# A change to a kernel

A Trainium2 kernel in raw Bass. Each change is traced through the code before it is run; then its result is given, and at the end why.

## The inputs

From the reference program:

~~~python
kernel_name = 'mk_flamingo_gated_d1_seqx_r4_ff72a6'
~~~

The reference program's inputs, by name, type and shape:

~~~text
x: float32 [4, 512, 512]
ctx_1024: float32 [4, 512, 256]
g_xattn: float32 [1]
g_ffn: float32 [1]
L0_xattn_Wq: float32 [128, 256]
L0_xattn_bq: float32 [128]
L0_xattn_Wk: float32 [128, 256]
L0_xattn_bk: float32 [128]
L0_ffn_gate_w: float32 [8, 512]
L0_ffn_router_bias: float32 [8]
L0_ffn_W1: float32 [8, 512, 352]
L0_ffn_W3: float32 [8, 512, 352]
L0_ffn_W2: float32 [8, 352, 512]
L0_ffn_sw1: float32 [704, 512]
L0_ffn_sw3: float32 [704, 512]
L0_ffn_sw2: float32 [512, 704]
~~~

## The kernel

This version passes the check below. Parts that the changes do not touch are left out, as marked.

~~~python
from contextlib import ExitStack
import concourse.bass as bass
from concourse import mybir
P = 128
B, L, D = 4, 512, 512
C, DQ = 256, 128
E, F = 8, 352
KC = D // P
CC = C // P
TB = L // P
TT = B * TB
FCH = [128, 128, 96]
W13, W2C = KC * 2 * F, len(FCH) * D
WC = W13 + W2C
PIECES = [(0, W13 // 2), (W13 // 2, W13 // 2), (W13, W2C)]
PARTS = 8
PART = 2 * WC // PARTS
RAW = 3 * W2C
RING = 3
TAG = 1 + E
XW = D + TAG
RT = (2 * TT * P + E * (P - 1)) // P
EPS = 1e-5
ORDER = """N0 N1 Q0 Q1 U0 L0 L1 X0 E0 U1 V0 E1 D0 X1 N2 D1 A0 W0 L2 U2 V1 E2 A1 X2 N3 D2 W1 L3 E3 U3 V2 A2 D3
X3 W2 A3 U4 V3 M0 X4 M1 W3 U5 V4 M2 X5 R0 R1 M3 W4 T0 T1 U6 V5 X6 W5 G0 G1 R2 R3 U7 V6 X7 T2 T3 W6 V7
W7 G2 G3""".split()
Y0 = TT + TB
YACC = Y0 + 1
F32, F32R = mybir.dt.float32, mybir.dt.float32r
I32, U32 = mybir.dt.int32, mybir.dt.uint32
ALU = mybir.AluOpType
ACT = mybir.ActivationFunctionType
AX = mybir.AxisListType.X
def flamingo_kernel(nc, x, ctxT, wqk, bqk, gwT, rbias, gates, wall, out, xn_dram, xs_dram):
    x_t = x.rearrange("b (t p) d -> p b t d", p=P)
    out_b = out[0:TT * P].rearrange("(b t p) d -> p b t d", p=P, t=TB)
    xn_t = xn_dram.rearrange("(t p) d -> t p d", p=P)
    xs_t = xs_dram.rearrange("(t p) d -> t p d", p=P)
    with ExitStack() as es:
        def sem(name):
            return es.enter_context(nc.semaphore(name))
        place = {"at": (nc.sbuf_base + 31) // 32 * 32}
        def sb(name, shape, dt, at=None):
            n = 4
            for s in shape[1:]:
                n *= s
            off = place["at"] if at is None else at
            t = nc.alloc_sbuf_tensor_at(name, shape, dt, offset=off)
            if at is None:
                place["at"] += (n + 31) // 32 * 32
            return t
        acc = sb("acc", [P, TT * D], F32)
        ident = sb("ident", [P, P], F32)
        gw_f = sb("gw_f", [P, KC * E], F32)
# ... lines 55 to 115 left out
        ctx_f = sb("ctx_f", [P, CC * L], F32)
        rows = sb("rows", [P, 2, D], F32)
        blank = sb("blank", [P, XW], F32)
        assert place["at"] <= 229376, place["at"]
        place["at"] = arena
        xs = sb("xs", [P, 2, D], F32)
        xT_h = sb("xT_h", [P, KC, P], F32R)
        xT_l = sb("xT_l", [P, KC, P], F32R)
        xd_at = place["at"]
        xd = sb("xd", [P, 4, XW], F32)
        score = sb("score", [P, TT, E], F32)
        sel = sb("sel", [P, TT, E], F32)
        top8 = sb("top8", [P, TT, 8], F32)
        idx8 = sb("idx8", [P, TT, 8], U32)
        idxf = sb("idxf", [P, TT, 2], F32)
        one_hot = [sb(f"one_hot{k}", [P, TT, E], F32) for k in range(2)]
        mask = sb("mask", [P, TT * E], F32R)
        ones = sb("ones", [P, P], F32R)
        tmp = sb("tmp", [P, TT, E], F32)
        cnt = sb("cnt", [P, TT, E], F32)
        pre = [sb(f"pre{k}", [P, TT, E], F32) for k in range(2)]
        wsum = sb("wsum", [P, TT], F32)
        ntile = sb("ntile", [P, E], F32)
        first = sb("first", [P, E], F32)
        first_r = sb("first_r", [P, E], F32)
        slot_f = sb("slot_f", [P, TT], F32)
        slot = sb("slot", [P, 2, TT], U32)
        passed = sb("passed", [P, RT + 1, E - 1], F32)
        tile_f = sb("tile_f", [P, 4, RT + 1], F32)
        tile_tab = sb("tile_tab", [P, 3, RT + 1], I32)
        IN_RING, SPLIT, COLUMN = range(3)
        load_tab = sb("load_tab", [P, 3, RT + 2], I32)
        LOAD, INTO, FOLLOWING = range(3)
        assert place["at"] <= 229376, place["at"]
        place["at"] = xd_at
        ysb = sb("ysb", [P, 2, D], F32)
        bank = [es.enter_context(nc.psum_tensor(f"bank{i}", [P, 512], F32)) for i in range(8)]
        s_const = sem("s_const")
        s_pool_c = sem("s_pool_c")
        s_zero = sem("s_zero")
        s_fill = sem("s_fill")
        s_wqk_h, s_wqk_l = sem("s_wqk_h"), sem("s_wqk_l")
        s_tanh = sem("s_tanh")
        s_x, s_ctx = sem("s_x"), sem("s_ctx")
        s_ctx_h, s_ctx_l = sem("s_ctx_h"), sem("s_ctx_l")
        s_q_ps, s_q_h, s_q_l = sem("s_q_ps"), sem("s_q_h"), sem("s_q_l")
        s_bn1, s_rstd1, s_lnx = sem("s_bn1"), sem("s_rstd1"), sem("s_lnx")
        s_lx_ps, s_lx_h, s_lx_l = sem("s_lx_ps"), sem("s_lx_h"), sem("s_lx_l")
        s_e_ps, s_max, s_exp, s_rsum, s_att = (sem(f"s_{n}") for n in ("e_ps", "max", "exp", "rsum", "att"))
        s_at_ps, s_at_h, s_at_l = sem("s_at_ps"), sem("s_at_h"), sem("s_at_l")
        s_xm_ps, s_x1 = sem("s_xm_ps"), sem("s_x1")
        s_bn2, s_rstd2, s_xn = sem("s_bn2"), sem("s_rstd2"), sem("s_xn")
        s_xn_st = [sem(f"s_xn_st{k}") for k in range(2)]
        s_xt_ps, s_xt_h, s_xt_l = sem("s_xt_ps"), sem("s_xt_h"), sem("s_xt_l")
        s_lg_ps, s_lg = sem("s_lg_ps"), sem("s_lg")
        s_dve, s_pool = sem("s_dve"), sem("s_pool")
        s_score = sem("s_score")
        s_mask, s_rank_ps, s_route, s_slot = sem("s_mask"), sem("s_rank_ps"), sem("s_route"), sem("s_slot")
        s_xd = [sem(f"s_xd{k}") for k in range(4)]
        s_sc = [sem(f"s_sc{k}") for k in range(4)]
        s_wraw = [sem(f"s_wraw{k}") for k in range(3)]
        s_whi = [sem(f"s_whi{k}") for k in range(3)]
        s_sraw = [sem(f"s_sraw{k}") for k in range(2)]
# ... lines 179 to 186 left out
        s_tag_in = [sem(f"s_tag_in{k}") for k in range(4)]
        s_out, s_added = sem("s_out"), sem("s_added")
        b_h1, b_h3, b_gT, b_y, b_xT = bank[0], bank[1], bank[2], bank[3:5], bank[5]
        b_of = {n: bank[4 + k] for k, names in enumerate((
# ... lines 191 to 193 left out
        def wait_alone(eng, semaphore, value):
            value = eng.to_reg(value)
            eng.wait_ge(s_pool_c, 2)
            eng.wait_ge(semaphore, value)
        block = es.enter_context(nc.Block())
        @block.sync
        def _(sp):
            ctx_t = ctxT.rearrange("b (c p) l -> p b c l", p=P)
            def load_ctx(b):
                dst = ctx_f[:, :].rearrange("p (o c l) -> p o c l", o=1, c=CC)
                sp.dma_start(dst, ctx_t[:, bass.ds(b, 1)]).then_inc(s_ctx, 16)
            def load_x(b):
                dst = acc[:, b * TB * D:(b + 1) * TB * D].rearrange("p (t d) -> p t d", t=TB)
                sp.dma_start(dst, x_t[:, b]).then_inc(s_x, 16)
            for k in range(2):
                sp.sem_inc(s_xn_st[k], 16)
            def store_x2(b):
                sp.wait_ge(s_yacc, YACC if isinstance(b, int) and b == B - 1 else b * TB + (TB + 1))
                sp.dma_start(out_b[:, bass.ds(b, 1)],
                             acc[:, bass.ds(b * TB * D, TB * D)].rearrange("p (o t d) -> p o t d", o=1, t=TB)).then_inc(s_out, 16)
# ... lines 214 to 223 left out
            def attention_io(b, more):
                if more:
                    sp.wait_ge(s_ctx_l, b + 1)
                    load_ctx(b + 1)
                for t in range(TB):
                    sp.wait_ge(s_xn, b * TB + (t + 1))
                    sp.dma_start(xn_t[bass.ds(b * TB + t, 1)].rearrange("o p d -> p o d"),
                                 rows[:, t % 2:t % 2 + 1, :]).then_inc(s_xn_st[t % 2], 16)
# ... lines 232 to 235 left out
            attention_io(1, True)
            with sp.Fori(2, B - 1) as b:
                attention_io(b, True)
                store_x2(b - 2)
            attention_io(B - 1, False)
            store_x2(B - 3)
            def load_xs(t, k):
                sp.dma_start(xs[:, k:k + 1, :], xs_t[bass.ds(t, 1), :, 0:D].rearrange("o p d -> p o d")).then_inc(s_xs[k], 16)
            def load_tag(t, k):
                sp.dma_start(tag[:, k:k + 1, :], xs_t[bass.ds(t, 1), :, D:XW].rearrange("o p d -> p o d")).then_inc(s_tag_in[k], 16)
            sp.wait_ge(s_xm_ps, TT)
            for k in range(2):
                sp.wait_ge(s_xn_st[k], 16 + 16 * TT // 2)
            def load_raw(e, n):
                lo, w = PIECES[n]
                sp.dma_start(raw[:, n * W2C:n * W2C + w], wall[:, bass.ds(e * WC + (2 * WC + lo), w)]).then_inc(s_wraw[n], 16)
            def load_xd(t):
                sp.dma_start(xd[:, t % 4, 0:D], xn_t[t]).then_inc(s_xd[t % 4], 16)
# ... lines 254 to 268 left out
            for t in range(2):
                load_xs(t, t)
                load_tag(t, t)
            store_x2(B - 2)
            for t in range(2, 4):
                sp.wait_ge(s_xT_ps, t - 1)
                load_xs(t, t % 2)
            store_x2(B - 1)
            for n in range(3):
                sp.wait_ge(s_wlo, 3 + n + 1)
                load_raw(2, n)
            def ahead(t, k):
                sp.wait_ge(s_xT_ps, t + 3)
                load_xs(t + 4, k % 2)
                sp.wait_ge(s_added, t * 16 + 16)
                load_tag(t + 2, (k + 2) % 4)
            def raw_following(t):
                e = sp.value_load(load_tab[0:1, FOLLOWING, bass.ds(t, 1)], min_val=0, max_val=E - 1)
                with sp.If(e > 0):
                    e = sp.value_load(load_tab[0:1, FOLLOWING, bass.ds(t, 1)], min_val=1, max_val=E - 1)
                    for n in range(3):
                        wait_alone(sp, s_wlo, e * 3)
                        load_raw(e, n)
            sp.wait_ge(s_route, 1)
            for t in range(4):
                ahead(t, t)
                if t == 1:
                    for n in range(3):
                        sp.wait_ge(s_wlo, 6 + n + 1)
                        load_raw(3, n)
                if t >= 2:
                    raw_following(t)
            with sp.Fori(1, (RT - 4) // 4) as j:
                for k in range(4):
                    ahead(j * 4 + k, k)
                    raw_following(j * 4 + k)
            for t in range((RT - 4) // 4 * 4, RT - 2):
                if t < RT - 4:
                    ahead(t, t % 4)
                else:
                    sp.wait_ge(s_added, t * 16 + 16)
                    load_tag(t + 2, (t + 2) % 4)
                raw_following(t)
            sp.wait_ge(s_added, 16 * RT + 32)
        @block.gpsimd
        def _(pool):
            gp = nc.gpsimd
            gp.memset(ident[:, :], 0.0).then_inc(s_pool_c, 1)
            gp.memset(blank[:, :], 0.0).then_inc(s_zero, 1)
            pool.wait_ge(s_pool_c, 1)
            gp.affine_select(out=ident[:, :], in_=ident[:, :], compare_op=ALU.not_equal, fill=1.0,
                             base=0, pattern=[[-1, P]], channel_multiplier=1).then_inc(s_pool_c, 1)
            gp.memset(neg_half[:, :], -0.5).then_inc(s_pool_c, 1)
            imprecise = dict(channel_multiplier=0, allow_small_or_imprecise_dtypes=True)
            gp.iota(iota_e[:, :], pattern=[[1, E]], base=0, **imprecise)
            gp.iota(iota_t[:, :], pattern=[[1, RT + 1]], base=0, **imprecise)
            gp.iota(iota_k[:, :], pattern=[[P, TT]], base=0, **imprecise)
            gp.iota(tags[:, :, 0].bitcast(I32), pattern=[[P, TT]], base=0, channel_multiplier=1)
            gp.memset(below[:, :, :], 1.0).then_inc(s_pool_c, 1)
            gp.memset(step_r[:, :], 1.0).then_inc(s_pool_c, 1)
            gp.memset(upper_f[:, :], 1.0).then_inc(s_pool_c, 1)
            pool.wait_ge(s_zero, 1)
            gp.iota(blank[:, D:D + 1].bitcast(I32), pattern=[[0, 1]], base=TT * P, channel_multiplier=1).then_inc(s_zero, 1)
            for k in range(2):
                half_k = slice(k * P // 2, (k + 1) * P // 2)
                pool.dma_start(out[TT * P + k * P // 2:TT * P + (k + 1) * P // 2], blank[half_k, 0:D]).then_inc(s_added, 16)
            pool.wait_ge(s_pool_c, 6)
            for e in range(1, E):
                if (e + 2) % RING == 0:
                    gp.memset(step_r[:, e - 1:e], 1.0 - RING)
            gp.affine_select(out=below[:, :, :], in_=below[:, :, :], compare_op=ALU.is_gt, fill=0.0,
                             base=0, pattern=[[1, E], [-1, E]], channel_multiplier=0)
            gp.affine_select(out=upper_f[:, :], in_=upper_f[:, :], compare_op=ALU.is_gt, fill=0.0,
                             base=0, pattern=[[1, P]], channel_multiplier=-1).then_inc(s_pool_c, 1)
            def context_lo(b):
                pool.wait_ge(s_ctx_h, b + 1)
                gp.tensor_tensor(ctx_l[:, :, :].rearrange("p c l -> p (c l)"), ctx_f[:, :],
                                 f(ctx_h[:, :, :].rearrange("p c l -> p (c l)")), ALU.subtract).then_inc(s_ctx_l, 1)
            def rstd_1(b):
                wait_alone(pool, s_bn1, b + 1)
                gp.tensor_scalar(ve[:, :], mv[:, :, 1], EPS, None, ALU.add).then_inc(s_pool, 1)
                gp.tensor_scalar(mv[:, :, 0], mv[:, :, 0], -1.0, None, ALU.mult).then_inc(s_pool, 1)
                pool.wait_ge(s_pool, b * 9 + 2)
                gp.tensor_tensor(rstd[:, :], ve[:, :], neg_half[:, :], ALU.pow).then_inc(s_pool, 1)
                pool.wait_ge(s_pool, b * 9 + 3)
                gp.tensor_tensor(nb[:, :], mv[:, :, 0], rstd[:, :], ALU.mult).then_inc(s_rstd1, 1)
            def rstd_2(b, t):
                two = slice(t, t + 2)
                wait_alone(pool, s_bn2, b * TB + (t + 2))
                gp.tensor_scalar(ve2[:, two], mv2[:, two, 1], EPS, None, ALU.add).then_inc(s_pool, 1)
                gp.tensor_scalar(mv2[:, two, 0], mv2[:, two, 0], -1.0, None, ALU.mult).then_inc(s_pool, 1)
                pool.wait_ge(s_pool, b * 9 + (5 + 3 * (t // 2)))
                gp.tensor_tensor(rstd2[:, two], ve2[:, two], neg_half[:, two], ALU.pow).then_inc(s_pool, 1)
                pool.wait_ge(s_pool, b * 9 + (6 + 3 * (t // 2)))
                gp.tensor_tensor(nb2[:, two], mv2[:, two, 0], rstd2[:, two], ALU.mult).then_inc(s_rstd2, 1)
            def load_part(i):
                if i >= 2:
                    pool.wait_ge(s_shared, i - 1)
                part = slice(i * PART, (i + 1) * PART)
                pool.dma_start(raw[:, i % 2 * PART:(i % 2 + 1) * PART], wall[:, part]).then_inc(s_sraw[i % 2], 16)
                pool.dma_start(ring_h[:, part], wall[:, part]).then_inc(s_shi[i % 2], 16)
            def split_part(i):
                part = slice(i * PART, (i + 1) * PART)
                pool.wait_ge(s_sraw[i % 2], 16 * (i // 2 + 1))
                pool.wait_ge(s_shi[i % 2], 16 * (i // 2 + 1))
                gp.tensor_tensor(ring_l[:, part], raw[:, i % 2 * PART:(i % 2 + 1) * PART], f(ring_h[:, part]),
                                 ALU.subtract).then_inc(s_shared, 1)
                if i + 2 < PARTS:
                    load_part(i + 2)
# ... lines 378 to 387 left out
            split_part(7)
            with pool.Fori(1, B) as b:
                context_lo(b)
                rstd_1(b)
                rstd_2(b, 0)
                rstd_2(b, 2)
            def split_weights(e, at):
                load_hi(e, at, range(3))
                for n in range(3):
                    split_piece(e, at, n)
            def load_hi(e, at, pieces):
                for n in pieces:
                    lo, w = PIECES[n]
                    pool.dma_start(ring_h[:, bass.ds(at + lo, w)], wall[:, bass.ds(e * WC + (2 * WC + lo), w)]).then_inc(s_whi[n], 16)
            def split_piece(e, at, n):
                lo, w = PIECES[n]
                wait_alone(pool, s_wraw[n], e * 16 + 16)
                wait_alone(pool, s_whi[n], e * 16 + 16)
                part = bass.ds(at + lo, w)
                gp.tensor_tensor(ring_l[:, part], raw[:, n * W2C:n * W2C + w], f(ring_h[:, part]),
                                 ALU.subtract).then_inc(s_wlo, 1)
# ... lines 409 to 416 left out
            pool.wait_ge(s_y, TT)
            split_weights(1, 0)
            pool.wait_ge(s_y, Y0)
            split_weights(2, WC)
            pool.wait_ge(s_route, 1)
            pool.wait_ge(s_out, 16 * B)
            def add_tile(t, k):
                wait_alone(pool, s_ycp, t + 3)
                wait_alone(pool, s_added, t * 16 + 32)
                pool.indirect_dma_start(out, bass.IndirectOffsetOnAxis(tag[:, k, 0:1].bitcast(U32), 0),
                                        ysb[:, k % 2, :], None, compute_op=ALU.add).then_inc(s_added, 16)
            def next_hi(t):
                e = pool.value_load(load_tab[0:1, LOAD, bass.ds(t + 2, 1)], min_val=0, max_val=E - 1)
                with pool.If(e > 0):
                    at = pool.value_load(load_tab[0:1, INTO, bass.ds(t + 2, 1)], min_val=0, max_val=(RING - 1) * WC)
                    load_hi(e, at, (0, 1))
            def next_lo(t, back, pieces):
                place = bass.ds(t + (2 - back), 1)
                e = pool.value_load(load_tab[0:1, LOAD, place], min_val=0, max_val=E - 1)
                with pool.If(e > 0):
                    e = pool.value_load(load_tab[0:1, LOAD, place], min_val=RING, max_val=E - 1)
                    at = pool.value_load(load_tab[0:1, INTO, place], min_val=0, max_val=(RING - 1) * WC)
                    if 2 not in pieces:
                        load_hi(e, at, (2,))
                    for n in pieces:
                        split_piece(e, at, n)
            def step(t, k):
                next_lo(t, 2, (2,))
                next_lo(t, 1, (0, 1))
                add_tile(t, k)
                next_hi(t)
            with pool.Fori(0, RT // 4) as j:
                for k in range(4):
                    step(j * 4 + k, k)
            for t in range(RT // 4 * 4, RT):
                if t < RT - 1:
                    next_lo(t, 2, (2,))
                if t < RT - 2:
                    next_lo(t, 1, (0, 1))
                add_tile(t, t % 4)
        @block.scalar
        def _(act):
            a = nc.scalar
            act.wait_ge(s_const, 16 * 5)
            a.activation(wqk_h[:, :, :].rearrange("p c n -> p (c n)"), wqk_f, ACT.Copy).then_inc(s_wqk_h, 1)
            a.activation(gw_h[:, :], gw_f[:, :], ACT.Copy).then_inc(s_wqk_h, 1)
            a.activation(tg[:, :], gate_in[:, :], ACT.Tanh).then_inc(s_tanh, 1)
            def copy_hi(dst, src, ready, count, done):
                act.wait_ge(ready, count)
                a.activation(dst, src, ACT.Copy).then_inc(done, 1)
            def hidden(u):
                act.wait_ge(s_h1, u + 1)
                act.wait_ge(s_g, u + 1)
                a.activation(silu[:, :], b_h1[:, 0:F], ACT.Tanh, scale=0.5).then_inc(s_th, 1)
            def gT_hi(u):
                act.wait_ge(s_gT_ps, u + 1)
                a.activation(gT_h[:, :, :].rearrange("p c n -> p (c n)")[:, 0:2 * P], b_gT[:, 0:2 * P], ACT.Copy)
                a.activation(gT_h[0:FCH[2], 2, :], b_gT[0:FCH[2], 2 * P:3 * P], ACT.Copy).then_inc(s_gT_h, 1)
            def attention(b, shared):
                def tile(t):
                    return acc[:, bass.ds(b * TB * D + t * D, D)]
                def stage_N(t):
                    if t == 0:
                        wait_alone(act, s_rstd1, b + 1)
                    if t < 2:
                        wait_alone(act, s_xn_st[t], b * 32 + 16)
                    a.activation(rows[:, t % 2, :], tile(t), ACT.Identity, bias=nb[:, t:t + 1],
                                 scale=rstd[:, t:t + 1]).then_inc(s_lnx, 1)
                def stage_Q(k):
                    act.wait_ge(s_q_ps, b * 2 + (k + 1))
                    a.activation(qk_h[:, k, :], b_of[f"Q{k}"][:, :], ACT.Identity, bias=bias_qk[:, k:k + 1]).then_inc(s_q_h, 1)
                def stage_L(t):
                    copy_hi(lnxT_h[:, :, t * P:(t + 1) * P], b_of[f"L{t}"][:, :].rearrange("p (c l) -> p c l", c=TB),
                            s_lx_ps, b * TB + (t + 1), s_lx_h)
                def stage_E(t):
                    act.wait_ge(s_max, b * TB + (t + 1))
                    a.activation(att[:, t % 2, :], b_of[f"E{t}"][:, :], ACT.Exp, bias=nmax[:, t:t + 1],
                                 accum_out=esum[:, t:t + 1]).then_inc(s_exp, 1)
                def stage_D(t):
                    act.wait_ge(s_rsum, b * TB + (t + 1))
                    a.activation(att[:, t % 2, :], att[:, t % 2, :], ACT.Copy, scale=rsum[:, t:t + 1]).then_inc(s_att, 1)
                def stage_A(t):
                    copy_hi(attT_h[:, :, t * P:(t + 1) * P], b_of[f"A{t}"][:, :].rearrange("p (c l) -> p c l", c=TB),
                            s_at_ps, b * TB + (t + 1), s_at_h)
                def stage_R(t):
                    if t % 2 == 0:
                        wait_alone(act, s_rstd2, b * 2 + (t // 2 + 1))
                    if t >= 2:
                        wait_alone(act, s_xn_st[t % 2], b * 32 + 32)
                    a.activation(rows[:, t % 2, :], tile(t), ACT.Identity, bias=nb2[:, t:t + 1],
                                 scale=rstd2[:, t:t + 1]).then_inc(s_xn, 1)
                def stage_T(t):
                    copy_hi(xTs_h[:, t, :], b_of[f"T{t}"][:, :], s_xt_ps, b * TB + (t + 1), s_xt_h)
                stages = {"N": stage_N, "Q": stage_Q, "L": stage_L, "E": stage_E, "D": stage_D, "A": stage_A,
                          "R": stage_R, "T": stage_T}
                if shared:
                    stages |= {"U": lambda q: hidden(b * 8 + (q - 8)), "V": lambda q: gT_hi(b * 8 + (q - 8))}
                act.wait_ge(s_ctx, b * 16 + 16)
                a.activation(ctx_h[:, :, :].rearrange("p c l -> p (c l)"), ctx_f[:, :], ACT.Copy).then_inc(s_ctx_h, 1)
                for name in ORDER:
                    if name[0] in stages:
                        stages[name[0]](int(name[1]))
            act.sem_inc(s_g, 1)
            act.sem_inc(s_ycp, 2)
            attention(0, False)
            with act.Fori(1, B) as b:
                attention(b, True)
            act.wait_ge(s_lg, B)
            act.wait_ge(s_xn_st[0], 16 + 16 * TT // 2)
            act.wait_ge(s_xn_st[1], 16 + 16 * TT // 2)
            act.wait_ge(s_fill, 16)
            a.activation(score[:, :, :].rearrange("p t e -> p (t e)"), logits[:, :], ACT.Sigmoid).then_inc(s_score, 1)
            u0 = 8 * (B - 1)
            hidden(u0)
            for q in range(1, 8):
                hidden(u0 + q)
                gT_hi(u0 + q - 1)
            def hidden_silu(u):
                act.wait_ge(s_h1, u + 1)
                act.wait_ge(s_g, u + 1)
                a.activation(silu[:, :], b_h1[:, 0:F], ACT.Silu).then_inc(s_silu, 1)
            def xT_hi(n):
                act.wait_ge(s_xT_ps, n + 1)
                a.activation(xT_h[:, :, :].rearrange("p c n -> p (c n)"), b_xT[:, :], ACT.Copy).then_inc(s_xT_h, 1)
            xT_hi(0)
            hidden_silu(2 * TT)
            gT_hi(2 * TT - 1)
            xT_hi(1)
            def routed(t, k, j, nxt, turn):
                if nxt:
                    hidden_silu(t + (2 * TT + 1))
                gT_hi(t + 2 * TT)
                if turn:
                    xT_hi(t + 2)
                column = act.value_load(tile_tab[0:1, COLUMN, bass.ds(t, 1)], min_val=1, max_val=E)
                wait_alone(act, s_y, t + (Y0 + 1))
                wait_alone(act, s_tag_in[k], j * 16 + 16)
                wait_alone(act, s_added, t * 16 + 16)
                a.activation(ysb[:, k % 2, :], b_y[k % 2][:, :], ACT.Copy,
                             scale=tag[:, k, bass.ds(column, 1)]).then_inc(s_ycp, 1)
            act.wait_ge(s_route, 1)
            with act.Fori(0, (RT - 2) // 4) as j:
                for k in range(4):
                    routed(j * 4 + k, k, j, True, True)
            for t in range((RT - 2) // 4 * 4, RT):
                routed(t, t % 4, t // 4, t + 1 < RT, t + 2 < RT)
        @block.vector
        def _(dve):
            v = nc.vector
            chain = {"n": 0}
            def link(ins, base=0):
                chain["n"] += 1
                ins.then_inc(s_dve, 1)
                if isinstance(base, int):
                    dve.wait_ge(s_dve, base + chain["n"])
                else:
                    wait_alone(dve, s_dve, base + chain["n"])
            dve.wait_ge(s_wqk_h, 2)
            v.tensor_tensor(wqk_l[:, :, :].rearrange("p c n -> p (c n)"), wqk_f,
                            f(wqk_h[:, :, :].rearrange("p c n -> p (c n)")), ALU.subtract).then_inc(s_wqk_l, 1)
            v.tensor_tensor(gw_l[:, :], gw_f[:, :], f(gw_h[:, :]), ALU.subtract).then_inc(s_wqk_l, 1)
            dve.wait_ge(s_tanh, 1)
            per_b = 1 + TB
            def half(u):
                dve.wait_ge(s_th, u + 1)
                v.scalar_tensor_tensor(out=silu[:, :], in0=silu[:, :], scalar=1.0, in1=b_h1[:, 0:F],
                                       op0=ALU.add, op1=ALU.mult).then_inc(s_silu, 1)
            def shared_product(u):
                dve.wait_ge(s_silu, u + 2)
                dve.wait_ge(s_h3, u + 1)
                v.scalar_tensor_tensor(out=g[:, :], in0=silu[:, :], scalar=0.5, in1=b_h3[:, 0:F],
                                       op0=ALU.mult, op1=ALU.mult).then_inc(s_g, 1)
            def gT_lo(u):
                dve.wait_ge(s_gT_h, u + 1)
                v.tensor_tensor(gT_l[:, :, :].rearrange("p c n -> p (c n)")[:, 0:2 * P], b_gT[:, 0:2 * P],
                                f(gT_h[:, :, :].rearrange("p c n -> p (c n)")[:, 0:2 * P]), ALU.subtract)
                v.tensor_tensor(gT_l[0:FCH[2], 2, :], b_gT[0:FCH[2], 2 * P:3 * P], f(gT_h[0:FCH[2], 2, :]),
                                ALU.subtract).then_inc(s_gT_l, 1)
            def add_shared(n, count, k=0):
                tile = acc[:, bass.ds(n * D, D)]
                dve.wait_ge(s_y, count + 1)
                v.scalar_tensor_tensor(out=tile, in0=b_y[k][:, :], scalar=tg[:, 1:2], in1=tile,
                                       op0=ALU.mult, op1=ALU.add).then_inc(s_yacc, 1)
            def copy_logits(b):
                dve.wait_ge(s_lg_ps, b + 1)
                v.tensor_copy(logits[:, bass.ds(b * TB * E, TB * E)], b_of["G"][:, 0:TB * E]).then_inc(s_lg, 1)
            def sub_hi(dst, src, hi, ready, count, done):
                dve.wait_ge(ready, count)
                v.tensor_tensor(dst, src, f(hi), ALU.subtract).then_inc(done, 1)
            def attention(b, shared):
                chain["n"] = 0
                base = b * per_b
                def tile(t):
                    return acc[:, bass.ds(b * TB * D + t * D, D)]
                def cols(t):
                    return slice(t * P, (t + 1) * P)
                def stage_Q(k):
                    dve.wait_ge(s_q_h, b * 2 + (k + 1))
                    v.scalar_tensor_tensor(out=qk_l[:, k, :], in0=b_of[f"Q{k}"][:, :], scalar=bias_qk[:, k:k + 1],
                                           in1=f(qk_h[:, k, :]), op0=ALU.add, op1=ALU.subtract).then_inc(s_q_l, 1)
                def stage_L(t):
                    sub_hi(lnxT_l[:, :, cols(t)], b_of[f"L{t}"][:, :].rearrange("p (c l) -> p c l", c=TB),
                           lnxT_h[:, :, cols(t)], s_lx_h, b * TB + (t + 1), s_lx_l)
                def stage_E(t):
                    dve.wait_ge(s_e_ps, b * TB + (t + 1))
                    v.tensor_reduce(nmax[:, t:t + 1], b_of[f"E{t}"][:, :], AX, ALU.max, negate=True).then_inc(s_max, 1)
                def stage_D(t):
                    dve.wait_ge(s_exp, b * TB + (t + 1))
                    v.reciprocal(rsum[:, t:t + 1], esum[:, t:t + 1]).then_inc(s_rsum, 1)
                def stage_A(t):
                    sub_hi(attT_l[:, :, cols(t)], b_of[f"A{t}"][:, :].rearrange("p (c l) -> p c l", c=TB),
                           attT_h[:, :, cols(t)], s_at_h, b * TB + (t + 1), s_at_l)
                def stage_M(t):
                    dve.wait_ge(s_xm_ps, b * TB + (t + 1))
                    v.scalar_tensor_tensor(out=tile(t), in0=b_of[f"M{t}"][:, :], scalar=tg[:, 0:1], in1=tile(t),
                                           op0=ALU.mult, op1=ALU.add).then_inc(s_x1, 1)
                    wait_alone(dve, s_x1, b * TB + (t + 1))
                    link(v.bn_stats(st[:, TB + t, :], tile(t)), base)
                    v.bn_aggr(mv2[:, t, :], st[:, TB + t, :]).then_inc(s_bn2, 1)
                def stage_T(t):
                    sub_hi(xTs_l[:, t, :], b_of[f"T{t}"][:, :], xTs_h[:, t, :], s_xt_h, b * TB + (t + 1), s_xt_l)
                stages = {"Q": stage_Q, "L": stage_L, "E": stage_E, "D": stage_D, "A": stage_A, "M": stage_M, "T": stage_T}
                if shared:
                    stages |= {"U": lambda q: half(b * 8 + (q - 8)), "X": lambda q: shared_product(b * 8 + (q - 8)),
                               "V": lambda q: gT_lo(b * 8 + (q - 8)),
                               "W": lambda q: add_shared(b * TB + (q // 2 - TB), b * TB + (q // 2 - TB)) if q % 2 else None}
                wait_alone(dve, s_x, b * 16 + 16)
                for t in range(TB):
# ... lines 645 to 656 left out
            attention(0, False)
            with dve.Fori(1, B) as b:
                attention(b, True)
            copy_logits(B - 1)
# ... lines 661 to 664 left out
            def over(ap, n):
                return ap.rearrange("p (o k) -> p o k", o=1).broadcast_to([P, n, ap.shape[1]])
            dve.wait_ge(s_score, 1)
            dve.wait_ge(s_pool_c, 7)
            link(v.tensor_tensor(sel[:, :, :], score[:, :, :], over(rb[:, :], TT), ALU.add), base)
            for t in range(TT):
                o = v.max(top8[:, t, :], sel[:, t, :])
# ... lines 672 to 681 left out
            v.memset(f(ones[:, :]), 1.0)
            v.tensor_tensor(mask[:, :].rearrange("p (t e) -> p t e", t=TT), one_hot[0][:, :, :], one_hot[1][:, :, :], ALU.add).then_inc(s_mask, 1)
            weighted = tags[:, :, 1:TAG]
            link(v.tensor_tensor(tmp[:, :, :], one_hot[0][:, :, :], one_hot[1][:, :, :], ALU.add), base)
            link(v.tensor_tensor(weighted, tmp[:, :, :], score[:, :, :], ALU.mult), base)
            link(v.tensor_reduce(wsum[:, :], weighted, AX, ALU.add), base)
            link(v.tensor_scalar(wsum[:, :], wsum[:, :], 1e-12, None, ALU.max), base)
            link(v.reciprocal(wsum[:, :], wsum[:, :]), base)
            link(v.tensor_tensor(weighted, weighted, wsum[:, :].rearrange("p (t o) -> p t o", o=1).broadcast_to([P, TT, E]), ALU.mult), base)
            link(v.tensor_scalar(weighted, weighted, tg[:, 1:2], None, ALU.mult), base)
            shared_product(u0)
            def add_last(i):
                if i >= TB:
                    dve.wait_ge(s_yacc, TT - 2 * TB + i + 2)
                add_shared(TT - TB + i % TB, TT - TB + i, i % 2)
            def shared_step(q):
                half(u0 + q)
                gT_lo(u0 + q - 1)
                shared_product(u0 + q)
                if q >= 2:
                    add_last(q - 2)
# ... lines 703 to 706 left out
            while s < TT:
                v.tensor_copy(pre[1 - k][:, 0:s, :], pre[k][:, 0:s, :])
                link(v.tensor_tensor(pre[1 - k][:, s:, :], pre[k][:, s:, :], pre[k][:, 0:TT - s, :], ALU.add), base)
                s, k = 2 * s, 1 - k
            incl = pre[k]
            total = incl[:, TT - 1:TT, :].rearrange("p o e -> p e o")
            cmp = tmp[:, :, :].rearrange("p t e -> p (t e)").rearrange("p (e t) -> p e t", e=E)
            link(v.tensor_tensor(cmp, total.broadcast_to([P, E, TT]), over(iota_k[:, :], E), ALU.is_gt), base)
            link(v.tensor_reduce(ntile[:, :], cmp, AX, ALU.add), base)
            link(v.tensor_scalar(ntile[:, :], ntile[:, :], 1.0, None, ALU.max), base)
            less = tmp[:, 0:E, :]
            link(v.tensor_tensor(less, below[:, :, :], over(ntile[:, :], E), ALU.mult), base)
            link(v.tensor_reduce(first[:, :], less, AX, ALU.add), base)
            link(v.tensor_scalar(first_r[:, :], first[:, :], float(P), None, ALU.mult), base)
            link(v.tensor_tensor(cnt[:, :, :], incl[:, :, :], cnt[:, :, :], ALU.subtract), base)
            link(v.tensor_tensor(cnt[:, :, :], cnt[:, :, :], over(first_r[:, :], TT), ALU.add), base)
            link(v.tensor_tensor(cnt[:, :, :].rearrange("p t e -> p (t e)"), b_rank[0][:, 0:TT * E],
                                 cnt[:, :, :].rearrange("p t e -> p (t e)"), ALU.add), base)
            for k in range(2):
                link(v.tensor_tensor(tmp[:, :, :], one_hot[k][:, :, :], cnt[:, :, :], ALU.mult), base)
                link(v.tensor_reduce(slot_f[:, :], tmp[:, :, :], AX, ALU.add), base)
                link(v.tensor_copy(slot[:, k, :], slot_f[:, :]), base)
            dve.sem_inc(s_slot, 1)
            shared_step(1)
            shared_step(2)
            fe = over(first[:, 1:E], RT + 1)
            link(v.tensor_tensor(passed[:, :, :], iota_t[:, :].rearrange("p (t o) -> p t o", o=1).broadcast_to([P, RT + 1, E - 1]), fe, ALU.is_ge), base)
            link(v.tensor_reduce(tile_f[:, 1, :], passed[:, :, :], AX, ALU.add), base)
            link(v.tensor_tensor(passed[:, :, :], passed[:, :, :],
                                 over(step_r[:, 0:E - 1], RT + 1), ALU.mult), base)
            link(v.tensor_reduce(tile_f[:, 0, :], passed[:, :, :], AX, ALU.add), base)
            expert = tile_f[:, 1, :]
            link(v.tensor_scalar(tile_f[:, 0, :], tile_f[:, 0, :], float(WC), 2.0 * WC, ALU.mult, ALU.add), base)
            v.tensor_copy(tile_tab[:, IN_RING, :], tile_f[:, 0, :])
            v.tensor_scalar(tile_tab[:, SPLIT, :], expert, 3.0, 3.0, ALU.mult, ALU.add)
            v.tensor_scalar(tile_tab[:, COLUMN, :], expert, 1.0, None, ALU.add)
            v.memset(tile_f[:, 2:4, RT:RT + 1], 0.0)
            v.tensor_tensor(tile_f[:, 2, 0:RT], tile_f[:, 1, 1:RT + 1], tile_f[:, 1, 0:RT], ALU.subtract)
            link(v.tensor_scalar(tile_f[:, 3, 0:RT], tile_f[:, 1, 0:RT], float(RING), None, ALU.add), base)
            link(v.tensor_tensor(tile_f[:, 2, :], tile_f[:, 2, :], tile_f[:, 3, :], ALU.mult), base)
            link(v.tensor_scalar(tile_f[:, 3, :], tile_f[:, 2, :], float(E), None, ALU.is_lt), base)
            link(v.tensor_tensor(tile_f[:, 2, :], tile_f[:, 2, :], tile_f[:, 3, :], ALU.mult), base)
            v.memset(load_tab[:, :, 0:2], 0)
            v.tensor_copy(load_tab[:, LOAD, 2:RT + 2], tile_f[:, 2, 0:RT])
            v.tensor_copy(load_tab[:, INTO, 2:RT + 2], tile_f[:, 0, 0:RT])
            link(v.tensor_scalar(tile_f[:, 1, :], tile_f[:, 2, :], 1.0, None, ALU.add), base)
            link(v.tensor_scalar(tile_f[:, 0, :], tile_f[:, 2, :], 0.0, None, ALU.is_gt), base)
            link(v.tensor_tensor(tile_f[:, 1, :], tile_f[:, 1, :], tile_f[:, 0, :], ALU.mult), base)
            link(v.tensor_scalar(tile_f[:, 0, :], tile_f[:, 1, :], float(E), None, ALU.is_lt), base)
            link(v.tensor_tensor(load_tab[:, FOLLOWING, 2:RT + 2], tile_f[:, 1, 0:RT], tile_f[:, 0, 0:RT], ALU.mult), base)
            dve.sem_inc(s_route, 1)
            for q in range(3, 8):
                shared_step(q)
            def xT_lo(n):
                dve.wait_ge(s_xT_h, n + 1)
                v.tensor_tensor(xT_l[:, :, :].rearrange("p c n -> p (c n)"), b_xT[:, :],
                                f(xT_h[:, :, :].rearrange("p c n -> p (c n)")), ALU.subtract).then_inc(s_xT_l, 1)
            def product(u):
                dve.wait_ge(s_silu, u + 2)
                dve.wait_ge(s_h3, u + 1)
                v.tensor_tensor(g[:, :], silu[:, :], b_h3[:, 0:F], ALU.mult).then_inc(s_g, 1)
            xT_lo(0)
            gT_lo(2 * TT - 1)
            product(2 * TT)
            xT_lo(1)
            add_last(2 * TB - 2)
            add_last(2 * TB - 1)
            def routed(t, nxt, turn):
                gT_lo(t + 2 * TT)
                if nxt:
                    product(t + (2 * TT + 1))
                if turn:
                    xT_lo(t + 2)
            with dve.Fori(0, (RT - 2) // 2) as j:
                for k in range(2):
                    routed(j * 2 + k, True, True)
            for t in range((RT - 2) // 2 * 2, RT):
                routed(t, t + 1 < RT, t + 2 < RT)
        @block.tensor
        def _(pe):
            t_ = nc.tensor
            def product3(out, pairs):
                n = 0
                for sh, sl, mh, ml in pairs:
                    for s, m in ((sh, mh), (sh, ml), (sl, mh)):
                        o = t_.matmul(out, s, m, start=(n == 0), stop=(n == 3 * len(pairs) - 1))
                        n += 1
                return o
            def turn(dst, src, s):
                for c in range(4):
                    o = t_.transpose(dst[:, c * P:(c + 1) * P], src[:, c * P:(c + 1) * P], ident[:, :])
                o.then_inc(s, 1)
            def up(which, r, xh, xl):
                pairs = []
                for c in range(KC):
                    lo = c * 2 * F + which * F
                    pairs.append((xh[:, c * P:(c + 1) * P], xl[:, c * P:(c + 1) * P],
                                  ring_h[:, bass.ds(r + lo, F)], ring_l[:, bass.ds(r + lo, F)]))
                product3((b_h1, b_h3)[which][:, 0:F], pairs).then_inc((s_h1, s_h3)[which], 1)
            def turn_g(u):
                pe.wait_ge(s_g, u + 2)
                for c, w in enumerate(FCH):
                    o = t_.transpose(b_gT[0:w, c * P:(c + 1) * P], g[:, c * P:c * P + w], ident[:, :])
                o.then_inc(s_gT_ps, 1)
            def down(u, r, k, start, stop):
                pe.wait_ge(s_gT_l, u + 1)
                n, last = 0, 3 * len(FCH) - 1
                for c, w in enumerate(FCH):
                    lo = W13 + c * D
                    mh, ml = ring_h[0:w, bass.ds(r + lo, D)], ring_l[0:w, bass.ds(r + lo, D)]
                    for s, m in ((gT_h[0:w, c, :], mh), (gT_h[0:w, c, :], ml), (gT_l[0:w, c, :], mh)):
                        o = t_.matmul(b_y[k][:, :], s, m, start=(start and n == 0), stop=(stop and n == last))
                        n += 1
                return o
            def shared_up(u, q, which):
                if which == 0:
                    pe.wait_ge(s_silu, u + 1)
                up(which, q % 2 * WC, xTs_h[:, q // 2, :], xTs_l[:, q // 2, :])
            def shared_down(u, q, n):
                if q % 2 == 0:
                    pe.wait_ge(s_yacc, n + 1)
                o = down(u, q % 2 * WC, 0, q % 2 == 0, q % 2 == 1)
                if q % 2:
                    o.then_inc(s_y, 1)
            def attention(b, shared):
                def stage_Q(k):
                    if k == 0:
                        pe.wait_ge(s_ctx_l, b + 1)
                    cols = slice(k * DQ, (k + 1) * DQ)
                    product3(b_of[f"Q{k}"][:, :], [(wqk_h[:, c, cols], wqk_l[:, c, cols], ctx_h[:, c, :], ctx_l[:, c, :])
                                                   for c in range(CC)]).then_inc(s_q_ps, 1)
                def stage_L(t):
                    pe.wait_ge(s_lnx, b * TB + (t + 1))
                    if t == 0 and shared:
                        pe.wait_ge(s_lg, b)
                    if t == 2:
                        pe.wait_ge(s_lx_l, b * TB + 2)
                    if t == 3:
                        pe.wait_ge(s_at_l, b * TB + 1)
                    turn(b_of[f"L{t}"], rows[:, t % 2, :], s_lx_ps)
                def stage_E(t):
                    if t == 0:
                        pe.wait_ge(s_q_l, b * 2 + 2)
                    if t == 3:
                        pe.wait_ge(s_lx_l, b * TB + 3)
                    rs = slice(t * P, (t + 1) * P)
                    product3(b_of[f"E{t}"][:, :], [(qk_h[:, 0, rs], qk_l[:, 0, rs], qk_h[:, 1, :], qk_l[:, 1, :])]).then_inc(s_e_ps, 1)
                def stage_A(t):
                    pe.wait_ge(s_att, b * TB + (t + 1))
                    if t == 0:
                        pe.wait_ge(s_lx_l, b * TB + 1)
                    if t == 3:
                        pe.wait_ge(s_at_l, b * TB + 2)
                    turn(b_of[f"A{t}"], att[:, t % 2, :], s_at_ps)
                def stage_M(t):
                    if t == 0:
                        pe.wait_ge(s_lx_l, b * TB + TB)
                        pe.wait_ge(s_at_l, b * TB + TB)
                    rs = slice(t * P, (t + 1) * P)
                    product3(b_of[f"M{t}"][:, :], [(lnxT_h[:, c, rs], lnxT_l[:, c, rs], attT_h[:, c, :], attT_l[:, c, :])
                                                   for c in range(TB)]).then_inc(s_xm_ps, 1)
                def stage_T(t):
                    pe.wait_ge(s_xn, b * TB + (t + 1))
                    turn(b_of[f"T{t}"], rows[:, t % 2, :], s_xt_ps)
                def stage_G(t):
                    pe.wait_ge(s_xt_l, b * TB + (t + 1))
                    o = product3(b_of["G"][:, t * E:(t + 1) * E],
                                 [(xTs_h[:, t, c * P:(c + 1) * P], xTs_l[:, t, c * P:(c + 1) * P],
                                   gw_h[:, c * E:(c + 1) * E], gw_l[:, c * E:(c + 1) * E]) for c in range(KC)])
                    if t == TB - 1:
                        o.then_inc(s_lg_ps, 1)
# ... lines 878 to 888 left out
            pe.wait_ge(s_shared, PARTS)
            with pe.Fori(1, B) as b:
                attention(b, True)
            u0 = 8 * (B - 1)
            def last_up(i, which):
                shared_up(u0 + i, 2 * (i % TB) + i // TB, which)
            def last_down(i):
                pe.wait_ge(s_yacc, TT - TB + i)
                down(u0 + i, i // TB * WC, i % 2, True, True).then_inc(s_y, 1)
# ... lines 898 to 907 left out
            def turn_x(k, landed):
                pe.wait_ge(s_xs[k], landed)
                for c in range(KC):
                    o = t_.transpose(b_xT[:, c * P:(c + 1) * P], xs[:, k, c * P:(c + 1) * P], ident[:, :])
                o.then_inc(s_xT_ps, 1)
            turn_x(0, 16)
            r = pe.value_load(tile_tab[0:1, IN_RING, 0:1], min_val=0, max_val=(RING - 1) * WC)
            w = pe.value_load(tile_tab[0:1, SPLIT, 0:1], min_val=3, max_val=3 * E)
            xh, xl = (x[:, :, :].rearrange("p c n -> p (c n)") for x in (xT_h, xT_l))
            pe.wait_ge(s_xT_l, 1)
            pe.wait_ge(s_silu, 2 * TT + 1)
            pe.wait_ge(s_wlo, w)
            up(0, r, xh, xl)
            turn_g(2 * TT - 1)
            up(1, r, xh, xl)
            turn_x(1, 16)
            last_down(7)
            pe.wait_ge(s_yacc, YACC)
            def routed(t, k, j, nxt, turn):
                if nxt:
                    r = pe.value_load(tile_tab[0:1, IN_RING, bass.ds(t + 1, 1)], min_val=0, max_val=(RING - 1) * WC)
                    w = pe.value_load(tile_tab[0:1, SPLIT, bass.ds(t + 1, 1)], min_val=3, max_val=3 * E)
                    pe.wait_ge(s_xT_l, t + 2)
                    pe.wait_ge(s_silu, t + (2 * TT + 2))
                    pe.wait_ge(s_wlo, w)
                    up(0, r, xh, xl)
                turn_g(t + 2 * TT)
                if nxt:
                    up(1, r, xh, xl)
                if turn:
                    turn_x(k, j * 16 + 32)
                r0 = pe.value_load(tile_tab[0:1, IN_RING, bass.ds(t, 1)], min_val=0, max_val=(RING - 1) * WC)
                pe.wait_ge(s_ycp, t + 1)
                down(t + 2 * TT, r0, k, True, True).then_inc(s_y, 1)
            with pe.Fori(0, (RT - 2) // 2) as j:
                for k in range(2):
                    routed(j * 2 + k, k, j, True, True)
            for t in range((RT - 2) // 2 * 2, RT):
                routed(t, t % 2, t // 2, t + 1 < RT, t + 2 < RT)
def kernel(**inputs):
    import numpy as np
    import concourse.bacc as bacc
    from concourse.bass_utils import run_bass_kernel_spmd as run
    a = {k: np.asarray(v) for k, v in inputs.items()}
    def expert(w1, w3, w2):
        up = np.concatenate([w1.reshape(KC, P, F), w3.reshape(KC, P, F)], axis=2).transpose(1, 0, 2)
        pad = np.concatenate([w2, np.zeros((len(FCH) * P - F, D), w2.dtype)])
        return np.concatenate([up.reshape(P, W13), pad.reshape(len(FCH), P, D).transpose(1, 0, 2).reshape(P, W2C)], axis=1)
    sw1, sw3, sw2 = (a["L0_ffn_" + n].T for n in ("sw1", "sw3", "sw2"))
    parts = [expert(sw1[:, s:s + F], sw3[:, s:s + F], sw2[s:s + F]) for s in (0, F)]
    parts += [expert(a["L0_ffn_W1"][e], a["L0_ffn_W3"][e], a["L0_ffn_W2"][e]) for e in range(E)]
    arrays = {
        "x": a["x"],
        "ctxT": a["ctx_1024"].transpose(0, 2, 1),
        "wqk": np.concatenate([a["L0_xattn_Wq"], a["L0_xattn_Wk"]]).T,
        "bqk": np.stack([a["L0_xattn_bq"], a["L0_xattn_bk"]], axis=1),
        "gwT": a["L0_ffn_gate_w"].T,
        "rbias": np.broadcast_to(a["L0_ffn_router_bias"], (P, E)),
        "gates": np.broadcast_to(np.concatenate([a["g_xattn"], a["g_ffn"]]), (P, 2)),
        "wall": np.concatenate(parts, axis=1),
    }
    arrays = {k: np.ascontiguousarray(v) for k, v in arrays.items()}
    nc = bacc.Bacc("TRN2", target_bir_lowering=False, num_devices=1)
    args = [nc.dram_tensor(k, v.shape, mybir.dt.from_np(v.dtype), kind="ExternalInput").ap() for k, v in arrays.items()]
    args.append(nc.dram_tensor("out", (TT * P + P, D), F32, kind="ExternalOutput").ap())
    args.append(nc.dram_tensor("xn_dram", (TT * P, D), F32, kind="Internal").ap())
    args.append(nc.dram_tensor("xs_dram", (RT * P, XW), F32, kind="Internal").ap())
    flamingo_kernel(nc, *args)
    return run(nc, [arrays], core_ids=[0]).results[0]["out"][:TT * P].reshape(B, L, D)
~~~

## The check

Each version is built for the chip and then run in the instruction-level simulator with its race detector on. The run must end, and the outputs must be finite and agree with the reference within bounds. A version can fail by a data race, a semaphore race, a deadlock, NaN or inf, wrong values, a read of memory that it has not written, or a refusal by the build. The simulator fills memory that was never written with NaN and refuses most reads of bytes that still belong to an earlier tile.

## Change 1, to the kernel above

~~~diff
--- before.py
+++ after.py
@@ -20,6 +20,7 @@
 TAG = 1 + E
 XW = D + TAG
 RT = (2 * TT * P + E * (P - 1)) // P
+LT = 2 * TT // 4 * 4
 EPS = 1e-5
 ORDER = """N0 N1 Q0 Q1 U0 L0 L1 X0 E0 U1 V0 E1 D0 X1 N2 D1 A0 W0 L2 U2 V1 E2 A1 X2 N3 D2 W1 L3 E3 U3 V2 A2 D3
 X3 W2 A3 U4 V3 M0 X4 M1 W3 U5 V4 M2 X5 R0 R1 M3 W4 T0 T1 U6 V5 X6 W5 G0 G1 R2 R3 U7 V6 X7 T2 T3 W6 V7
@@ -144,6 +145,7 @@
         tile_f = sb("tile_f", [P, 4, RT + 1], F32)
         tile_tab = sb("tile_tab", [P, 3, RT + 1], I32)
         IN_RING, SPLIT, COLUMN = range(3)
+        used = sb("used", [P, 1], I32)
         load_tab = sb("load_tab", [P, 3, RT + 2], I32)
         LOAD, INTO, FOLLOWING = range(3)
         assert place["at"] <= 229376, place["at"]
@@ -298,18 +300,20 @@
                         load_raw(3, n)
                 if t >= 2:
                     raw_following(t)
-            with sp.Fori(1, (RT - 4) // 4) as j:
+            with sp.Fori(1, LT // 4) as j:
                 for k in range(4):
                     ahead(j * 4 + k, k)
                     raw_following(j * 4 + k)
-            for t in range((RT - 4) // 4 * 4, RT - 2):
-                if t < RT - 4:
-                    ahead(t, t % 4)
-                else:
-                    sp.wait_ge(s_added, t * 16 + 16)
-                    load_tag(t + 2, (t + 2) % 4)
+            n_used = sp.value_load(used[0:1, :], min_val=LT, max_val=RT)
+            for t in range(LT, RT - 2):
+                with sp.If(n_used > t):
+                    if t < RT - 4:
+                        ahead(t, t % 4)
+                    else:
+                        sp.wait_ge(s_added, t * 16 + 16)
+                        load_tag(t + 2, (t + 2) % 4)
                 raw_following(t)
-            sp.wait_ge(s_added, 16 * RT + 32)
+            wait_alone(sp, s_added, n_used * 16 + 32)
         @block.gpsimd
         def _(pool):
             gp = nc.gpsimd
@@ -445,15 +449,19 @@
                 next_lo(t, 1, (0, 1))
                 add_tile(t, k)
                 next_hi(t)
-            with pool.Fori(0, RT // 4) as j:
+            with pool.Fori(0, LT // 4) as j:
                 for k in range(4):
                     step(j * 4 + k, k)
-            for t in range(RT // 4 * 4, RT):
+            n_used = pool.value_load(used[0:1, :], min_val=LT, max_val=RT)
+            for t in range(LT, RT):
                 if t < RT - 1:
                     next_lo(t, 2, (2,))
                 if t < RT - 2:
                     next_lo(t, 1, (0, 1))
-                add_tile(t, t % 4)
+                with pool.If(n_used > t):
+                    add_tile(t, t % 4)
+                if t < RT - 3:
+                    next_hi(t)
         @block.scalar
         def _(act):
             a = nc.scalar
@@ -555,11 +563,13 @@
                 a.activation(ysb[:, k % 2, :], b_y[k % 2][:, :], ACT.Copy,
                              scale=tag[:, k, bass.ds(column, 1)]).then_inc(s_ycp, 1)
             act.wait_ge(s_route, 1)
-            with act.Fori(0, (RT - 2) // 4) as j:
+            with act.Fori(0, LT // 4) as j:
                 for k in range(4):
                     routed(j * 4 + k, k, j, True, True)
-            for t in range((RT - 2) // 4 * 4, RT):
-                routed(t, t % 4, t // 4, t + 1 < RT, t + 2 < RT)
+            n_used = act.value_load(used[0:1, :], min_val=LT, max_val=RT)
+            for t in range(LT, RT):
+                with act.If(n_used > t):
+                    routed(t, t % 4, t // 4, t + 1 < RT, t + 2 < RT)
         @block.vector
         def _(dve):
             v = nc.vector
@@ -747,6 +757,8 @@
             link(v.tensor_scalar(tile_f[:, 3, :], tile_f[:, 2, :], float(E), None, ALU.is_lt), base)
             link(v.tensor_tensor(tile_f[:, 2, :], tile_f[:, 2, :], tile_f[:, 3, :], ALU.mult), base)
             v.memset(load_tab[:, :, 0:2], 0)
+            link(v.tensor_reduce(wsum[:, 0:1], ntile[:, :], AX, ALU.add), base)
+            v.tensor_copy(used[:, :], wsum[:, 0:1])
             v.tensor_copy(load_tab[:, LOAD, 2:RT + 2], tile_f[:, 2, 0:RT])
             v.tensor_copy(load_tab[:, INTO, 2:RT + 2], tile_f[:, 0, 0:RT])
             link(v.tensor_scalar(tile_f[:, 1, :], tile_f[:, 2, :], 1.0, None, ALU.add), base)
@@ -777,11 +789,13 @@
                     product(t + (2 * TT + 1))
                 if turn:
                     xT_lo(t + 2)
-            with dve.Fori(0, (RT - 2) // 2) as j:
+            with dve.Fori(0, LT // 2) as j:
                 for k in range(2):
                     routed(j * 2 + k, True, True)
-            for t in range((RT - 2) // 2 * 2, RT):
-                routed(t, t + 1 < RT, t + 2 < RT)
+            n_used = dve.value_load(used[0:1, :], min_val=LT, max_val=RT)
+            for t in range(LT, RT):
+                with dve.If(n_used > t):
+                    routed(t, t + 1 < RT, t + 2 < RT)
         @block.tensor
         def _(pe):
             t_ = nc.tensor
@@ -939,11 +953,13 @@
                 r0 = pe.value_load(tile_tab[0:1, IN_RING, bass.ds(t, 1)], min_val=0, max_val=(RING - 1) * WC)
                 pe.wait_ge(s_ycp, t + 1)
                 down(t + 2 * TT, r0, k, True, True).then_inc(s_y, 1)
-            with pe.Fori(0, (RT - 2) // 2) as j:
+            with pe.Fori(0, LT // 2) as j:
                 for k in range(2):
                     routed(j * 2 + k, k, j, True, True)
-            for t in range((RT - 2) // 2 * 2, RT):
-                routed(t, t % 2, t // 2, t + 1 < RT, t + 2 < RT)
+            n_used = pe.value_load(used[0:1, :], min_val=LT, max_val=RT)
+            for t in range(LT, RT):
+                with pe.If(n_used > t):
+                    routed(t, t % 2, t // 2, t + 1 < RT, t + 2 < RT)
 def kernel(**inputs):
     import numpy as np
     import concourse.bacc as bacc
~~~

### Trace

1. The diff in order.
   - A constant `LT = 2 * TT // 4 * 4` is added.
   - SBUF tensor `used` [P,1] I32 goes in between `tile_tab` and `load_tab`.
   - SP: its Fori bound, its tail under `If(n_used > t)`, and the last wait on `s_added`.
   - Pool: the Fori is shortened; in the tail `add_tile` is conditional and `next_hi` is explicit.
   - ACT, DVE and PE: Fori bounds, and tails under `If`. These touch `s_xs`, `s_tag_in`, `s_xT_*`, `s_silu`, `s_g`, `s_y`, `s_ycp` and `s_added`.
   - DVE routing: a linked reduce of `ntile` into `wsum[:, 0:1]`, and a copy to `used`.

2. Numbers. TT = 16 and E = 8, so RT = (4096 + 1016)//128 = 39 and LT = 32. SP's old bound (RT-4)//4 = 8 equals LT//4 = 8, and its tail stays 32..36. Pool's loop goes from 9 trips to 8, with tail 32..38. ACT goes from 9 to 8. DVE and PE go from 18 trips of two to 16. Every tail starts at tile 32.

3. Can `n_used` leave [32, 39]? `cmp` counts the k in 0..15 with total > 128k, which is ceil(total/128), and `ALU.max` with 1.0 raises empty experts to 1. The totals sum to 4096, so the sum is at least 32. With all experts occupied it is at most 4096/128 + 8·127/128, floored to 39. With z empty experts the excess over 32 is (127·(8-z) + 128z)/128, below 8 for z up to 6. The bounds hold, and both the skipped tiles and the loop floor are safe.

4. Who writes `used`, and is it in time? `ntile` is written by its linked max and nothing printed rewrites it. `wsum` was last read by the linked weight product, so its reuse follows a completed read. The reduce is linked, so the copy reads landed data. The copy itself carries no semaphore. DVE is a strict FIFO; five linked operations follow before `dve.sem_inc(s_route, 1)`, and the waits on `s_dve` for those later instructions cover the copy, as they cover the copies into `load_tab`. The result is fp32 to I32 of an exact small integer.

5. Does every reader of `used` stand behind that write? SP, Pool and ACT each execute `wait_ge(s_route, 1)` before their loops. DVE reads after its own links. PE shows no printed wait on `s_route`, but it executes `pe.wait_ge(s_yacc, YACC)` before its loop. YACC needs DVE's final `add_last`, which stands after the `s_route` increment in DVE's order. So PE is covered too.

6. Does adding a link break a count? `chain["n"]` is incremented by Python and each wait uses the running number; no printed constant counts past it. The lines that set `base` here are left out, but they come before the addition.

7. Middle case, n_used = 36. PE, ACT and DVE all run `routed(35)` with nxt and turn True, so tile 36 is projected and tile 37 transposed although neither is used.
   - PE waits `s_xT_l >= 37`, supplied by DVE's `xT_lo(36)` in `routed(34)`.
   - It waits for `s_silu` 69: two increments past those of tile 35's chain are not needed, since ACT's `hidden_silu` for the current tile 35 came in `routed(34)`.
   - It waits `s_wlo` for expert 7, 24, which the used tiles need as well, because each expert has at least one tile.
   - It turns tile 37, waiting for `s_xs[1]` 17·16 + 32 = 304, the nineteenth load on that slot. Odd tiles 1..37 are nineteen loads, and SP issued tile 37 in `ahead(33)`.
   All are supplied.

8. Can SP stop too early or wait for a skipped turn? `ahead(34)` waits `s_xT_ps >= 37`, reached by `routed(34)`'s transpose of tile 36; 34 < 36 on both engines. For t = 35 the else arm waits for `s_added` 576, which is 32 + 16·34, tiles 0..33 added. Tag 35 was loaded at t = 33, so ACT's wait on `s_tag_in[3]` for 8·16 + 16 = 144 (tiles 3, 7, ..., 35, nine loads) is met.

9. First boundary, n_used = 32: no tail body executes. PE's last trip is t = 31, turning tile 33, loaded in `ahead(29)`. Final wait: 32·16 + 32 = 544, exactly 32 initial plus 32 adds. For n_used = 39 it is 656, the old value. `wait_alone` takes a register expression already used as `e * 3`.

10. Do weight loads lose their order when `add_tile` is skipped? `next_hi(t)` acts only where `LOAD` is nonzero, which needs expert[t] to differ from expert[t+1]. Past the last used tile the expert is constant at 7, so `LOAD` is 0. Any real change has t < n_used - 1, where `add_tile(t)` ran with `s_ycp >= t + 3` before the overwrite. The tail's `next_hi` for t < 36 and `next_lo` bounds match the old trips: 0..35 for hi, 0..37 for the piece 2. `raw_following` remains outside the If. Counts on `s_wlo` agree.

11. Unconsumed work. For n_used < 39, SP leaves some `xs` and `tag` loads that no engine waits for. They were issued behind `s_xT_ps` or `s_added` waits that free their slots, so no buffer access clashes. `xs` rows of unused tiles come from the filled DRAM buffer (`act.wait_ge(s_fill, 16)`); the fill itself is in left-out lines. The final `s_added` wait does not cover these loads' semaphores, a small open point at kernel end.

12. Legality and space. The reduce and copy are SBUF operands on DVE; `used` adds 32 bytes and shifts `load_tab` by 32. The full total cannot be formed with lines left out. DVE gains its first `value_load`; the Trainium skill says each engine has its own sequencer and instruction stream, which fits a register branch there, but it states nothing about this load specifically.

13. Correction to step 7: the `s_silu` figure for `routed(35)` is t + 34 = 69. ACT/DVE produce one initial group of 32 shared increments plus one per routed tile; `hidden_silu` of tile 35 is u = 67, the sixty-eighth user increment, and DVE's own wait `s_silu >= u + 2` = 69 for that tile shows an initial offset of one. So 69 is met by tile 35's increment.

14. Weighing. All five engines branch on one value, and each wait has its increment in the same tile condition. The riskiest new access is the read of `used`, closed by the links before `dve.sem_inc(s_route, 1)`. The remaining doubt is the unawaited loads at the end. The forecast is a pass.

Verdict before the run: it passes the check (chance of passing: 77 in 100).

### Result

The version failed with a semaphore race.

~~~text
SemaphoreRace: The program ends on core 0 but no engine of the core is ordered after these semaphore increments. Wait for each on core 0 before the program ends (a plain Pool drain also waits for Pool's own DMAs):
  semaphore $184 s_tag_in1: SP (I-878) (incremented it to 160)
  semaphore $185 s_tag_in2: SP (I-931) (incremented it to 160)
~~~

## Trying a fix

Step 11 found it. Counts of 160 on `s_tag_in1` and `s_tag_in2` are the tenth loads, tags 37 and 38, issued by SP at t = 35 and 36; with `n_used` 37 ACT stops at tile 36. The loads must follow consumption, including Fori trips t = 30, 31.

~~~diff
--- before.py
+++ after.py
@@ -301,11 +301,11 @@
                 if t >= 2:
                     raw_following(t)
-            with sp.Fori(1, LT // 4) as j:
+            with sp.Fori(1, LT // 4 - 1) as j:
                 for k in range(4):
                     ahead(j * 4 + k, k)
                     raw_following(j * 4 + k)
             n_used = sp.value_load(used[0:1, :], min_val=LT, max_val=RT)
-            for t in range(LT, RT - 2):
-                with sp.If(n_used > t):
+            for t in range(LT - 4, RT - 2):
+                with sp.If(n_used > t + 2):
                     if t < RT - 4:
                         ahead(t, t % 4)
~~~

Tag t + 2 is used exactly when `n_used > t + 2`. PE turns tiles up to `n_used + 1`, so the `xs` load of tile t + 4 is needed under the same condition. Starting the tail at 28 covers small values of `n_used`. `raw_following` keeps its own `s_wlo` wait, and the final `s_added` wait is unchanged. The risks are a second fault hidden by this one and the four added unrolled bodies on SP; both look small. Chance of passing: 86 in 100.

The patched version passed the check.

The run confirms that holding back the tail loads ends the race; the patched version was not run on a chip. It cures the fault: tag and `xs` loads now stop where ACT and PE stop waiting. No load that an engine uses is lost, and the skipped tiles stay skipped. The guard is always true at t = 28 and 29, so it is needless there. Other values of `n_used` were not run.

## Why change 1 failed

The rule is in the message: at the program's end some engine has to be ordered after each of these loads' semaphore increments. Before the change, ACT ran `routed` for all RT tiles and PE turned each of them, so their waits met every tag and `xs` load. SP's closing wait covers only `s_added`. No engine reads the surplus tags, so the outputs are not at risk; a late increment was not tried on a chip.

The trace in hindsight. Step 11 reached the place and let it go: "The final `s_added` wait does not cover these loads' semaphores, a small open point at kernel end." It settled only whether buffers clash and where the `xs` rows come from, and step 14 demoted the rest to "remaining doubt". Its "For n_used < 39, SP leaves some `xs` and `tag` loads" is also too wide: for `n_used` 37 or 38 only tags are left, since the last `xs` load is tile 38 and PE turns it, which fits a message that names no `s_xs`.

Step 14's "each wait has its increment in the same tile condition" is false, since from tile 34 on tag `t` is issued under `n_used > t - 2` but awaited under `n_used > t`. It also checks one direction only; the reverse, a wait for each load's increment, fails. Setting `load_tag(t + 2, (t + 2) % 4)` beside `wait_alone(act, s_tag_in[k], j * 16 + 16)` under the same `n_used > t` shows up to two loads too many.

Step 9 took n_used = 32 as clean. There SP's Fori, through t = 31, would already load tags 32 and 33 and `xs` 34 and 35, while PE's last turn is 33 (not run). Step 7's case n_used = 36 would likewise leave `xs` 38 and tags 36 and 37 (not run). In the patched version the earlier start of the tail and the new condition together cover the first of these; the condition alone covers the second.

The counts 304, 576, 144 and 69 recount correctly.

To carry over. When a fixed tile count becomes a run-time count, compare for each prefetching load the last index issued with the last index waited for, since this checker requires every such DMA's increment to be ordered before the program ends.
